# A change to a kernel

A Trainium2 kernel in raw Bass. Each change is traced through the code before it is run; then its result is given, and at the end why.

## The inputs

From the reference program:

~~~python
kernel_name = 'mk_perceiver_d4_seqx_r4_d2b91f'
~~~

The reference program's inputs, by name, type and shape:

~~~text
x: float32 [16, 64, 256]
ctx_1024: float32 [16, 256, 256]
mask_BxSxS2_ff0: float32 [16, 64, 256]
mask_BxS2_if0: int32 [16, 256]
mask_BxS2_bf0: bool [16, 256]
L0_xattn_ln_g: float32 [256]
L0_xattn_ln_b: float32 [256]
L0_xattn_cln_g: float32 [256]
L0_xattn_cln_b: float32 [256]
L0_xattn_Wq: float32 [256, 1024]
L0_xattn_Wkv: float32 [256, 128]
L0_xattn_Wout: float32 [1024, 256]
L0_xattn_W1: float32 [256, 2048]
L0_xattn_W2: float32 [1024, 256]
L0_attn_w_qkv: float32 [768, 256]
L0_attn_w_fc: float32 [256, 256]
L0_attn_b_fc: float32 [256]
L0_attn_gamma: float32 [256]
L0_attn_beta: float32 [256]
L0_ffn_gate_w: float32 [256, 8]
L0_ffn_c_fc: float32 [8, 256, 1024]
L0_ffn_fc_bias: float32 [8, 1, 1024]
L0_ffn_c_proj: float32 [8, 1024, 256]
L0_ffn_proj_bias: float32 [8, 1, 256]
L1_xattn_W: float32 [256, 256]
L1_xattn_b: float32 [256]
L1_attn_wq: float32 [256, 256]
L1_attn_wk_a: float32 [64, 256]
L1_attn_wk_b: float32 [256, 64]
L1_attn_wv_a: float32 [64, 256]
L1_attn_wv_b: float32 [256, 64]
L1_attn_wo: float32 [256, 256]
L1_ffn_ln1_w: float32 [256]
L1_ffn_ln1_b: float32 [256]
L1_ffn_w1: float32 [1024, 256]
L1_ffn_b1: float32 [1024]
L1_ffn_ln2_w: float32 [1024]
L1_ffn_ln2_b: float32 [1024]
L1_ffn_w2: float32 [256, 1024]
L1_ffn_b2: float32 [256]
L2_xattn_Wq: float32 [256, 256]
L2_xattn_bq: float32 [256]
L2_xattn_Wk: float32 [256, 256]
L2_xattn_bk: float32 [256]
L2_xattn_Wv: float32 [256, 256]
L2_xattn_bv: float32 [256]
L2_xattn_Wo: float32 [256, 256]
L2_xattn_bo: float32 [256]
L2_attn_k: float32 [2048, 256]
L2_attn_v: float32 [2048, 256]
L2_ffn_Wg: float32 [8, 256]
L2_ffn_W1: float32 [8, 256, 1024]
L2_ffn_b1: float32 [8, 1024]
L2_ffn_W2: float32 [8, 1024, 256]
L2_ffn_b2: float32 [8, 256]
L3_xattn_Wq: float32 [256, 64]
L3_xattn_bq: float32 [64]
L3_xattn_Wo: float32 [64, 256]
L3_xattn_bo: float32 [256]
L3_attn_Wi: float32 [256, 64]
L3_attn_bi: float32 [64]
L3_attn_conv_w: float32 [5, 64]
L3_attn_conv_b: float32 [64]
L3_attn_Wp: float32 [64, 64]
L3_attn_bp: float32 [64]
L3_attn_Wh: float32 [64, 3]
L3_attn_bh: float32 [3]
L3_attn_Wq: float32 [64, 64]
L3_attn_bq: float32 [64]
L3_attn_Wk: float32 [64, 64]
L3_attn_bk: float32 [64]
L3_attn_Wv: float32 [64, 64]
L3_attn_bv: float32 [64]
L3_attn_W1: float32 [256, 64]
L3_attn_b1: float32 [64]
L3_attn_W2: float32 [64, 64]
L3_attn_b2: float32 [64]
L3_attn_Wo: float32 [64, 256]
L3_attn_bo: float32 [256]
L3_ffn_Wg: float32 [8, 256]
L3_ffn_W1: float32 [8, 256, 1024]
L3_ffn_b1: float32 [8, 1024]
L3_ffn_W2: float32 [8, 1024, 256]
L3_ffn_b2: float32 [8, 256]
~~~

## The kernel

This version passes the check below. Parts that the changes do not touch are left out, as marked.

~~~python
from contextlib import ExitStack
from itertools import zip_longest
import concourse.bass as bass
from concourse import mybir
ALU = mybir.AluOpType
ACT = mybir.ActivationFunctionType
F32 = mybir.dt.float32
BF16 = mybir.dt.bfloat16
I32 = mybir.dt.int32
U32 = mybir.dt.uint32
AX = mybir.AxisListType.X
P = 128
BATCH, SEQ, KEYS, D = 16, 64, 256, 256
# ... lines 14 to 16 left out
HEADS, DH = 16, 16
DV = DH + 1
PAIRS = HEADS // 2
# ... lines 20 to 33 left out
CONSTS = [
    ("ident", P, (P,)), ("tri", P, (P,)), ("ones", P, (P,)), ("batch_ones", P, (P,)),
# ... lines 36 to 75 left out
def view(region, at, shape, parts=P):
# ... lines 77 to 83 left out
    at, out = 0, {}
# ... lines 85 to 90 left out
        self.region, self.at = region, 0
# ... lines 92 to 114 left out
SIGNALS = {
    "ctx": 16, "mask": 16, "ctxT": 16, "ctx64": 16,
    "tanh": 2, "hidden": 2, "gated": 2, "l0x kvs": 2, "l0x o": 2, "l0x o turned": 2, "l0x oT": 4, "l0a qk": 2,
# ... lines 118 to 130 left out
        self.free = [ctx.enter_context(nc.semaphore(f"signal{n}")) for n in range(count)]
# ... lines 132 to 142 left out
def build(nc, ctx, dram, out):
    def sb(name, shape, dt=F32):
        return ctx.enter_context(nc.sbuf_tensor(name, shape, dt))
# ... lines 146 to 160 left out
    PS = ctx.enter_context(nc.psum_tensor("PS", [P, 4096], F32))
    K = views(CONST, CONSTS)
    TURNED = [PS[:, 2048:2560], PS[:, 2560:3072]]
    RANKS, COUNTS = PS[:, 2048:2176], PS[:, 2560:2688]
    LOGITS = PS[:, 3584:3584 + TILES * EXPERTS]
    DOWN = [PS[:, 3072:3072 + D], PS[:, 3584:3584 + D]]
    ident = K["ident"]
    S = Signals(nc, ctx, 132)
# ... lines 169 to 177 left out
    class Lane:
        def __init__(self, n):
            self.n = n
            at = 2048 * n
            self.psS, self.psA, self.psO = PS[:, at:at + 1024], PS[:, at + 1024:at + 1536], PS[:, at + 1536:at + 2048]
# ... lines 183 to 185 left out
            self.maxes = sb(f"maxes{n}", [P, PAIRS])
            self.sums, self.recs = (sb(f"{x}{n}", [P, 2 * PAIRS]) for x in ("sums", "recs"))
# ... lines 188 to 190 left out
        def S(self, name):
            return S(f"lane {self.n}: {name}")
# ... lines 193 to 251 left out
        yield from statistics(L, c, [src for src, _ in sources])
# ... lines 253 to 271 left out
    def transpose_x_tensor(L, pe, tag):
        yield
        L.wait(pe, tag + " normed", 1)
        for c in range(DC):
            last = nc.tensor.transpose(L.psA[:, c * P:(c + 1) * P], L.XN[:, c * P:(c + 1) * P], ident)
        last.then_inc(L.S(tag + " turned"), 1)
    def transpose_x_scalar(L, act, tag):
        yield
        L.wait(act, tag + " turned", 1)
        nc.scalar.copy(L.XNT.rearrange("p c t -> p (c t)"), L.psA[:, 0:D]).then_inc(L.S(tag + " xnT"), 1)
    def units(nk):
        n = min(4, 512 // nk)
        return [(b, range(g, g + n)) for four in range(0, PAIRS, 4) for b in range(2) for g in range(four, four + 4, n)]
    def exps_of(nk):
        return 1 if nk == SEQ else min(4, 512 // nk)
    def half(region, u, n):
        return region[:, u % 2 * 512:u % 2 * 512 + n]
    def attention_tensor(L, pe, tag, nk, query, key, value, into, ready, between=None, ones=True):
# ... lines 290 to 292 left out
        def scores(u):
# ... lines 294 to 296 left out
            for n, p in enumerate(pairs):
                last = nc.tensor.matmul(half(L.psS, u, 512)[:, n * nk:(n + 1) * nk], query(b, p), key(b, p),
# ... lines 299 to 304 left out
        for u, (b, pairs) in enumerate(todo):
# ... lines 306 to 311 left out
            for i in range(len(pairs) * nkc):
                last = nc.tensor.transpose(half(L.psS, u, 512)[0:kc, i * P:(i + 1) * P],
                                           half(L.PR, u, 512)[:, i * kc:(i + 1) * kc], ident)
# ... lines 315 to 317 left out
            for n, p in enumerate(pairs):
                for s in range(2) if ones else (0,):
                    at, wide = (SEQ * s, SEQ) if ones else (0, P)
                    last = product(
                        into(b, p, s) if ones else into(b, p),
                        lambda c: half(L.PT, u, 512)[0:kc, (n * nkc + c) * P + at:(n * nkc + c) * P + at + wide],
                        lambda c: value(b, c, p, s), nkc)
            last.then_inc(L.S(tag + " mixed"), 1)
    def attention_vector(L, dve, c, tag, nk, mask, after=None):
# ... lines 327 to 329 left out
        def masked_maximum(u):
            yield
            L.wait(dve, tag + " scores", u + 1)
            src = half(L.psS, u, n * nk).rearrange("p (h k) -> p h k", k=nk)
            if mask is not None:
                sm = half(L.SM, u, n * nk).rearrange("p (h k) -> p h k", k=nk)
                c.do(nc.vector.tensor_tensor(sm, src, mask(todo[u][0]).unsqueeze(1).broadcast_to([P, n, nk]), ALU.add))
                src = sm
            c.do(nc.vector.tensor_reduce(of_unit(L.maxes, u), src, AX, ALU.max))
            if exps_of(nk) == 1:
                nc.vector.tensor_tensor(half(L.SM, u, n * nk).rearrange("p (h k) -> p h k", k=nk), src,
                                        of_unit(L.maxes, u).unsqueeze(2).broadcast_to([P, n, nk]), ALU.subtract)\
# ... lines 342 to 349 left out
    def attention_scalar(L, act, tag, nk, mask, after=None, ones=True):
# ... lines 351 to 353 left out
        src = L.psS if mask is None else L.SM
        def exps(u):
            yield
            L.wait(act, tag + " max", u + 1)
            if exps_of(nk) == 1:
                nc.scalar.activation(half(L.PR, u, n * nk), half(L.SM, u, n * nk), ACT.Exp)\
                    .then_inc(L.S(tag + " probs"), 1)
                return
            for p in range(n):
                at = u % 2 * 4 + p
                sums = {} if ones else {"accum_out": L.sums[:, u * n + p:u * n + p + 1]}
                nc.scalar.activation(half(L.PR, u, 512)[:, p * nk:(p + 1) * nk], half(src, u, 512)[:, p * nk:(p + 1) * nk],
                                     ACT.Exp, bias=L.maxes[:, at:at + 1], **sums).then_inc(L.S(tag + " probs"), 1)
        yield from exps(0)
        for u in range(len(todo)):
# ... lines 369 to 371 left out
            nc.scalar.copy(half(L.PT, u, m)[0:kc, :], half(L.psS, u, m)[0:kc, :]).then_inc(L.S(tag + " probsT"), 1)
# ... lines 373 to 376 left out
    def project_tensor(L, pe, tag, weight):
        yield
        L.wait(pe, tag + " o", 1)
        for i in range(DC):
            last = nc.tensor.transpose(L.psS[:, i * P:(i + 1) * P], L.OO[:, i * P:(i + 1) * P], ident)
        last.then_inc(L.S(tag + " o turned"), 1)
        yield
        L.wait(pe, tag + " oT", 1)
        product(L.psA[:, 0:D], lambda i: L.OT[:, i * P:(i + 1) * P], lambda i: weight[:, i, :], DC)\
            .then_inc(L.S(tag + " y"), 1)
    def divide_mix(L, dve, c, tag, nk):
# ... lines 388 to 390 left out
        yield from c.step(nc.vector.reciprocal(L.head_recs[:].unsqueeze(2), mixes[:, :, DH:DV]))
        nc.vector.tensor_tensor(L.OO[:, 0:D].rearrange("p (h d) -> p h d", d=DH), mixes[:, :, 0:DH],
                                L.head_recs[:].unsqueeze(2).broadcast_to([P, HEADS, DH]), ALU.mult)\
            .then_inc(L.S(tag + " o"), 1)
    def project_scalar(L, act, tag):
        yield
        L.wait(act, tag + " o turned", 1)
        nc.scalar.copy(L.OT[:, 0:D], L.psS[:, 0:D]).then_inc(L.S(tag + " oT"), 1)
    def residual(L, dve, c, tag, bias):
# ... lines 400 to 402 left out
        if bias is not None:
            yield from c.step(nc.vector.tensor_tensor(L.XT, L.XT, bias, ALU.add))
# ... lines 405 to 438 left out
    def norm_all_tensor(pe):
        for t in range(TILES):
# ... lines 441 to 443 left out
            for q in range(DC):
                last = nc.tensor.transpose(PS[:, t % 4 * 512 + q * P:t % 4 * 512 + (q + 1) * P],
                                           XN_ALL[:, t, q * P:(q + 1) * P], ident)
            last.then_inc(S("x turned"), 1)
    def norm_all_scalar(act):
        for t in range(TILES):
            act.wait_ge(S("x turned"), t + 1)
            nc.scalar.copy(XNT_ALL[:, :, t * P:(t + 1) * P],
                           PS[:, t % 4 * 512:t % 4 * 512 + D].rearrange("p (c t) -> p c t", t=P)).then_inc(S("xT out"), 1)
    def head_queries(L, c, src, tag):
        for blk in range(DC):
            for b in range(2):
                at = 8 * (2 * blk + b)
                nc.vector.tensor_tensor(
                    L.QBD[:, at:at + 8, :],
                    src[:, blk, 64 * b:64 * b + 64].unsqueeze(1).broadcast_to([P, 8, SEQ]),
                    K["headmask"].unsqueeze(2).broadcast_to([P, 8, SEQ]), ALU.mult)\
# ... lines 461 to 467 left out
    def head17(p, s):
        return slice((2 * p + s) * DV, (2 * p + s + 1) * DV)
# ... lines 470 to 490 left out
    with nc.Block(no_gpsimd_drain=True) as block:
# ... lines 492 to 498 left out
        def _(dve):
# ... lines 500 to 509 left out
            c.go(nc.vector.tensor_scalar(COUNTING[:], PS[:, 3584:3584 + P], -1.0, None, ALU.add))
# ... lines 511 to 513 left out
        def _(pe):
            pe.wait_ge(S("loaded"), 32)
            nc.tensor.matmul(PS[:, 3584:3584 + P], K["ones"], K["tri"], start=True, stop=True).then_inc(S("counting"), 1)
# ... lines 517 to 521 left out
    GROUPS, GROUP = 2, TILES // 2
    def bank(n):
        return PS[:, 512 * n:512 * n + 512]
    SCORES, TURNS, MIXES, SIDE = [bank(0), bank(1)], [bank(2), bank(3)], [bank(4), bank(5)], [bank(6), bank(7)]
    class Group:
        def __init__(self, g):
            cut = slice(GROUP * g, GROUP * (g + 1))
            self.tiles = range(GROUP * g, GROUP * (g + 1))
            self.cols = cut
            self.var, self.rstd, self.tmp, self.once = (x[:, cut] for x in (AllTiles.var, AllTiles.rstd, AllTiles.tmp,
                                                                            AllTiles.rstd_once))
            self.tokens = slice(GROUP * P * g, GROUP * P * (g + 1))
    GROUPS_OF_TILES = [Group(g) for g in range(GROUPS)]
    class Free:
# ... lines 536 to 540 left out
        def until(self, n, sem, count):
            self.reader[n] = sem, count
# ... lines 543 to 558 left out
    KTA, VALUES_A = work(TILES, 2 * KEYS), work(4 * TILES, 64)
    CTX, CTXT_A = ([work(4, D), work(4, D)] for _ in range(2))
    HH, HHT = ([work(HID), work(HID)] for _ in range(2))
    TANH = [work(512), work(512)]
    CTXT_A = [x.rearrange("p a b -> p (a b)").rearrange("p (c t) -> p c t", c=DC) for x in CTXT_A]
    again = Work(REGION[:, QTA.shape[1] * 512 + TILES * 512 + 4 * TILES * 64:])
    SMA, PRA, PTA = ([again(512), again(512)] for _ in range(3))
    OOA, OTA = ([again(512), again(512)] for _ in range(2))
    MAXES_A, SUMS_A, RECS_A = [again(2), again(2)], [again(16), again(16)], [again(8), again(8)]
    MASKS = [x.rearrange("p (b k) -> p b k", k=KEYS) for x in TANH]
    late = Work(REGION)
    XNA, QKT, V256 = late(TILES, D), late(4, TOKENS), late(TILES, D)
    SMZ, PRZ = late(TILES, SEQ), late(TILES, SEQ)
    OOZ, OTZ = late(TILES, D), late(TILES // 2, 512)
    MAXES_Z, SUMS_Z, RECS_Z, ROWS_Z = (late(TILES) for _ in range(4))
    UNITS_A = TILES * PAIRS
    def a2_load(sp):
# ... lines 576 to 583 left out
        for t in range(TILES):
            sp.wait_ge(S("gated"), 2 * TILES)
            if t >= 2:
                sp.wait_ge(S("l0x masked"), PAIRS * (t - 1))
            sp.dma_start(MASKS[t % 2].rearrange("p b k -> p (b k)"), stacked("mask_f", t)).then_inc(S(f"mask {t % 2}"), 16)
# ... lines 589 to 600 left out
    def a2_vector(dve):
# ... lines 602 to 617 left out
        norm_ctx(0)
        for t in range(TILES):
            gate(t, 0)
            if t + 1 < TILES:
                norm_ctx(t + 1)
            gate(t, 1)
            if t:
                add_ffn(t - 1)
        add_ffn(TILES - 1)
        def maximum(u):
            t = u // PAIRS
            if u % PAIRS == 0:
                dve.wait_ge(S(f"mask {t % 2}"), 16 * (t // 2 + 1))
            if u == 0:
                dve.wait_ge(S("ffn"), TILES)
                dve.wait_ge(S("l0x v"), TILES)
            dve.wait_ge(S("l0x scores"), u + 1)
# ... lines 635 to 641 stand in the diff
            nc.vector.tensor_scalar(MAXES_A[u % 2], MAXES_A[u % 2], -1.0, None, ALU.mult).then_inc(S("l0x max"), 1)
        def divide(t, r):
            dve.wait_ge(S("l0x mixed"), PAIRS * t + 4 * (r + 1))
            c.do(nc.vector.reciprocal(RECS_A[r], SUMS_A[t % 2][:, 8 * r:8 * r + 8]))
            if t:
                dve.wait_ge(S("l0x o turned"), 2 * (t - 1) + r + 1)
            nc.vector.tensor_tensor(OOA[r].rearrange("p (m d) -> p m d", d=64), MIXES[r].rearrange("p (m d) -> p m d", d=64),
                                    RECS_A[r].unsqueeze(2).broadcast_to([P, 8, 64]), ALU.mult).then_inc(S("l0x o"), 1)
        def add_attention(t):
            dve.wait_ge(S("l0x half y"), 2 * t + 2)
            nc.vector.tensor_tensor(X[:, t, :], X[:, t, :], SIDE[1][:, 0:D], ALU.add).then_inc(S("l0x x"), 1)
            dve.wait_ge(S("l0x x"), t + 1)
            c.go(nc.vector.bn_stats(AllTiles.bn[:, t, :], X[:, t, :]))
        def norm_for_l0a(g):
            if g == 0:
                dve.wait_ge(S("l0x scores"), UNITS_A)
            group_rstd(c, g)
# ... lines 659 to 661 left out
        for u in range(UNITS_A + PAIRS):
            t, n = u // PAIRS, u % PAIRS
# ... lines 664 to 674 left out
        def weights_of_l0a(g):
            cols = GROUPS_OF_TILES[g].cols
            sm, pr, ps = (x[:, cols, :] for x in (SMZ, PRZ, bank(g).rearrange("p (t k) -> p t k", k=SEQ)))
            wide = lambda x: x[:, cols].unsqueeze(2).broadcast_to([P, GROUP, SEQ])
            dve.wait_ge(S("l0a scores"), g + 1)
            c.do(nc.vector.tensor_reduce(MAXES_Z[:, cols], ps, AX, ALU.max))
            nc.vector.tensor_tensor(sm, ps, wide(MAXES_Z), ALU.subtract).then_inc(S("l0a max"), 1)
# ... lines 682 to 709 left out
    def a2_scalar(act):
# ... lines 711 to 720 left out
        def keep_hidden(t):
            for h in range(2):
# ... lines 723 to 725 left out
                nc.scalar.copy(HHT[t % 2][:, 512 * h:512 * h + 512], MIXES[h]).then_inc(S("hiddenT"), 1)
        def keep_ctx(t):
            for i in range(DC):
# ... lines 729 to 731 left out
                nc.scalar.copy(CTXT_A[t % 2][:, i, :], MIXES[i]).then_inc(S("ctxT"), 1)
        def keep_kv(t):
            act.wait_ge(S("l0x k"), t + 1)
            nc.scalar.copy(KTA[:, t, :], SIDE[1]).then_inc(S("l0x ks"), 1)
            act.wait_ge(S("l0x v"), t + 1)
            nc.scalar.copy(VALUES_A[:, 4 * t:4 * t + 4, :].rearrange("p j d -> p (j d)"), SIDE[1][:, 0:256])\
                .then_inc(S("l0x vs"), 1)
        keep_queries(0)
        keep_queries(1)
        for t in range(TILES):
            tanh(t, 0)
            if t:
                keep_hidden(t - 1)
            tanh(t, 1)
            keep_ctx(t)
            keep_kv(t)
        keep_hidden(TILES - 1)
        def exps(u):
            t, p = u // PAIRS, u % PAIRS
            act.wait_ge(S("l0x max"), u + 1)
            if u >= 2:
# ... lines 753 to 775 stand in the diff
                keep_turned(u - 1)
            if u < UNITS_A:
                exps(u)
            if n == 7 and t < TILES:
                keep_o(t, 0)
            if n == 3 and t:
                keep_o(t - 1, 1)
        def keep_xnT(g):
            for i in range(DC):
                act.wait_ge(S("l0a x turned"), DC * g + i + 1)
                nc.scalar.copy(XNT_ALL[:, i, GROUPS_OF_TILES[g].tokens], SIDE[i]).then_inc(S("l0a xnT"), 1)
        def keep_qkv(g):
            tokens = GROUPS_OF_TILES[g].tokens
            for j in range(4):
                act.wait_ge(S("l0a qk made"), 4 * g + j + 1)
                nc.scalar.mul(QKT[:, j, tokens], SIDE[j % 2], D ** -0.5 if j < 2 else 1.0).then_inc(S("l0a qk"), 1)
            for n in range(2):
                act.wait_ge(S("l0a v"), 2 * g + n + 1)
                t = GROUP * g + 2 * n
                nc.scalar.copy(V256[:, t:t + 2, :].rearrange("p t d -> p (t d)"), SIDE[n]).then_inc(S("l0a vs"), 1)
        def exp_of_l0a(g):
            act.wait_ge(S("l0a max"), g + 1)
            nc.scalar.activation(PRZ[:, GROUPS_OF_TILES[g].cols, :], SMZ[:, GROUPS_OF_TILES[g].cols, :], ACT.Exp)\
# ... lines 799 to 804 left out
        for n in range(TILES // 2):
            act.wait_ge(S("l0a o turned"), n + 1)
            nc.scalar.copy(OTZ[:, n, :], SIDE[0]).then_inc(S("l0a oT"), 1)
    def a2_tensor(pe):
        free = Free(pe)
        turned_kept = [None, None]
        def queries(g):
            for h in range(8):
# ... lines 813 to 815 left out
                free.until(h % 2, S("l0x q"), 8 * g + h + 1)
# ... lines 817 to 823 left out
        def turn_hidden(t):
            for h in range(2):
# ... lines 826 to 828 left out
                for i in range(4):
                    at = 512 * h + i * P
                    last = nc.tensor.transpose(MIXES[h][:, i * P:(i + 1) * P], HH[t % 2][:, at:at + P], ident)
                last.then_inc(S("hidden turned"), 1)
                turned_kept[h] = S("hiddenT"), 2 * t + h + 1
        def turn_ctx(t):
            pe.wait_ge(S("ctx normed"), t + 1)
            for i in range(DC):
                if turned_kept[i]:
                    pe.wait_ge(*turned_kept[i])
                for j in range(4):
                    last = nc.tensor.transpose(MIXES[i][:, j * P:(j + 1) * P], CTX[t % 2][:, j, i * P:(i + 1) * P], ident)
                last.then_inc(S("ctx turned"), 1)
                turned_kept[i] = S("ctxT"), DC * t + i + 1
        def down(t):
# ... lines 844 to 847 left out
            free.until(0, S("ffn x"), t + 1)
# ... lines 849 to 852 left out
        def values(t):
# ... lines 854 to 857 left out
            last.then_inc(S("l0x v"), 1)
            free.until(1, S("l0x vs"), t + 1)
        pe.wait_ge(A_LOADED[1], 16)
        queries(0)
        queries(1)
        pe.wait_ge(A_LOADED[2], 16)
        for t in range(TILES):
            hidden(t, 0)
            if t:
                turn_hidden(t - 1)
            hidden(t, 1)
            turn_ctx(t)
            if t:
                down(t - 1)
            keys(t)
            values(t)
        turn_hidden(TILES - 1)
# ... lines 875 to 885 stand in the diff
        def turn(u):
            pe.wait_ge(S("l0x probs"), 2 * u + 2)
            if u >= 2:
                pe.wait_ge(S("l0x probsT"), u - 1)
            for i in range(4):
                last = nc.tensor.transpose(TURNS[u % 2][:, i * P:(i + 1) * P], PRA[u % 2][:, i * P:(i + 1) * P], ident)
# ... lines 892 to 919 stand in the diff
                           first=(r == 0), last_=(r == 1))
            last.then_inc(S("l0x half y"), 1)
            if r == 1:
                free.until(1, S("l0x x"), t + 1)
        pe.wait_ge(S("l0x q"), 16)
        pe.wait_ge(S("l0x vs"), TILES)
        pe.wait_ge(S("ffn x"), TILES)
        scores(0)
        scores(1)
        for u in range(UNITS_A + PAIRS):
            t, n = u // PAIRS, u % PAIRS
            if u < UNITS_A:
                turn(u)
            if u + 2 < UNITS_A:
                scores(u + 2)
            if 1 <= u <= UNITS_A:
# ... lines 936 to 946 stand in the diff
                pe.wait_ge(S("l0a normed"), t + 1)
            for i in range(DC):
                free.wait(i)
                for n, t in enumerate(GROUPS_OF_TILES[g].tiles):
                    last = nc.tensor.transpose(SIDE[i][:, n * P:(n + 1) * P], XNA[:, t, i * P:(i + 1) * P], ident)
                last.then_inc(S("l0a x turned"), 1)
                free.until(i, S("l0a xnT"), DC * g + i + 1)
        def qkv(g):
            pe.wait_ge(S("l0a xnT"), DC * (g + 1))
            tokens = GROUPS_OF_TILES[g].tokens
            for j in range(4):
                free.wait(j % 2)
                product(SIDE[j % 2], lambda i: A["l0a_wqkv"][:, i, j * P:(j + 1) * P], lambda i: XNT_ALL[:, i, tokens], DC)\
                    .then_inc(S("l0a qk made"), 1)
                free.until(j % 2, S("l0a qk"), 4 * g + j + 1)
            for n in range(2):
                free.wait(n)
# ... lines 964 to 968 left out
                free.until(n, S("l0a vs"), 2 * g + n + 1)
# ... lines 970 to 984 left out
        for n in range(TILES // 2):
            pe.wait_ge(S("l0a o"), 2 * n + 2)
            free.wait(0)
            for m in range(2):
                for i in range(DC):
                    at = (DC * m + i) * P
                    last = nc.tensor.transpose(SIDE[0][:, at:at + P], OOZ[:, 2 * n + m, i * P:(i + 1) * P], ident)
            last.then_inc(S("l0a o turned"), 1)
            free.until(0, S("l0a oT"), n + 1)
            pe.wait_ge(S("l0a oT"), n + 1)
# ... lines 995 to 999 left out
            free.until(1, S("l0a added"), 2 * n + 2)
# ... lines 1001 to 1027 left out
    def experts(layer, turn, capacity, softmax_first, early_params=(), late_params=None, side=None, ahead=None, store_output=False):
# ... lines 1029 to 1062 left out
        wide = lambda x: x.unsqueeze(2).broadcast_to([P, x.shape[1], EXPERTS])
# ... lines 1064 to 1086 left out
        with nc.Block(no_gpsimd_drain=True) as block:
            @block.sync
            def _(sp):
# ... lines 1090 to 1111 left out
                for n in range(blocks):
# ... lines 1113 to 1124 left out
                    if late_params and 1 <= n < 5:
                        name, at, params = late_params
                        cut = width(params) // 4
                        sp.dma_start(PARAM[:, at + (n - 1) * cut:at + n * cut], dram[name][:, (n - 1) * cut:n * cut])\
# ... lines 1129 to 1161 left out
            def _(pe):
                def turn_x(t, base):
# ... lines 1164 to 1166 left out
                    for q in range(DC):
                        last = nc.tensor.transpose(bank(t % 4)[:, q * P:(q + 1) * P], XN_ALL[:, t, q * P:(q + 1) * P], ident)
# ... lines 1169 to 1182 left out
                def turn_slots(n):
# ... lines 1184 to 1186 left out
                    for u, (at, m) in enumerate(parts):
                        for q in range(DC):
                            last = nc.tensor.transpose(TURNS5[q][:, at:at + m], ROWS[n % 2][0:m, u, q * P:(q + 1) * P],
                                                       ident[0:m, 0:m])
# ... lines 1191 to 1218 left out
                def turn_y(n):
# ... lines 1220 to 1222 left out
                    for u, (at, m) in enumerate(parts):
                        for q in range(DC):
                            last = nc.tensor.transpose(y_at(u, m)[:, q * P:(q + 1) * P], YT[n % 2][:, q, at:at + m], ident)
# ... lines 1226 to 1250 left out
            def _(act):
                def keep_x(t, base):
                    act.wait_ge(S("x turned"), base + t + 1)
                    nc.scalar.copy(XNT_ALL[:, :, t * P:(t + 1) * P],
                                   bank(t % 4)[:, 0:D].rearrange("p (c t) -> p c t", t=P)).then_inc(S("xT out"), 1)
                def keep_down(n):
                    if n >= 2:
                        act.wait_ge(S("y turned"), (n - 1) * n_parts)
                    for q in range(DC):
                        act.wait_ge(S("down"), DC * n + q + 1)
                        nc.scalar.copy(YT[n % 2][:, q, :], DOWNS[q][:, 0:size]).then_inc(S("yT"), 1)
# ... lines 1262 to 1264 left out
                if softmax_first:
                    nc.scalar.activation(VALUES, VALUES, ACT.Exp).then_inc(S("exp"), 1)
                else:
                    nc.scalar.activation(A8, A8, ACT.Exp).then_inc(S("exp"), 1)
                for n in range(blocks):
# ... lines 1270 to 1272 left out
                    for j in range(HB):
                        k = n * HB + j
                        act.wait_ge(S("up"), k + 1)
                        nc.scalar.activation(HT[n % 2][:, j, :], UPS[k % 3][:, 0:size], ACT.Gelu, bias=B1[n % 2][:, j:j + 1])\
# ... lines 1277 to 1284 left out
            def _(dve):
                c = Chain(dve, S("vector"))
                flat = lambda x: x.rearrange("p n e -> p (n e)")
                def route():
# ... lines 1289 to 1316 left out
                    for k in range(2):
                        c.go(nc.vector.tensor_tensor(
                            CHOICE[:, k * TILES:(k + 1) * TILES, :],
                            K["experts"].unsqueeze(1).broadcast_to([P, TILES, EXPERTS]),
                            INDEXF[:, :, k:k + 1].broadcast_to([P, TILES, EXPERTS]), ALU.is_equal))
# ... lines 1322 to 1349 left out
                    else:
# ... lines 1351 to 1360 left out
                        c.do(nc.vector.tensor_tensor(BELOW, UP_TO.unsqueeze(1).broadcast_to([P, blocks, EXPERTS]),
# ... lines 1362 to 1364 left out
                    c.do(nc.vector.tensor_tensor(RANK, RANK, BASE.unsqueeze(1).broadcast_to([P, 2 * TILES, EXPERTS]), ALU.add))
# ... lines 1366 to 1406 left out
                def add_choice(t, k):
                    if k == 0:
                        dve.wait_ge(S(f"fetched {t}"), 16)
                    else:
                        dve.wait_ge(S("half weighted"), t + 1)
                    nc.vector.scalar_tensor_tensor(X[:, t, :], FETCHED[:, t, k, :], WEIGHT[:, k * TILES + t:k * TILES + t + 1],
                                                   X[:, t, :], ALU.mult, ALU.add)\
                        .then_inc(S("weighted" if k else "half weighted"), 1)
# ... lines 1415 to 1450 left out
    class BesideL0Experts(NoSideWork):
# ... lines 1452 to 1454 left out
        def vector_first(self, dve, c):
            c.go(nc.vector.tensor_copy(IDB[:], ident))
# ... lines 1457 to 1491 left out
    UP = [PS[:, 0:1024], PS[:, 1024:2048]]
# ... lines 1493 to 1496 left out
    VALUES_APART = work(TILES, 2 * PAIRS, 2 * DV)
# ... lines 1498 to 1503 left out
    SM, PR, PT = ([work(512), work(512)] for _ in range(3))
# ... lines 1505 to 1520 left out
    def b2_pool(pool):
        def keys_apart(u, name):
            t, blk = u // 2, u % 2
            for b in range(2):
                nc.gpsimd.tensor_tensor(
                    KEYS_APART[t % 2][:, 2 * blk + b, :, :],
                    KT[:, blk, t * P + SEQ * b:t * P + SEQ * (b + 1)].unsqueeze(1).broadcast_to([P, 8, SEQ]),
                    K["headmask"].unsqueeze(2).broadcast_to([P, 8, SEQ]), ALU.mult).then_inc(S(name), 1)
# ... lines 1529 to 1531 left out
        for s in range(2):
            other = slice(DV * (1 - s), DV * (2 - s))
# ... lines 1534 to 1554 left out
    class Stream:
        def __init__(self, tag, scale, biased):
            self.tag, self.scale, self.biased = tag, scale, biased
        def S(self, name):
            return S(f"{self.tag} {name}")
        def maximum(self, dve, c, u):
            ps, sm = (x[u % 2].rearrange("p (h k) -> p h k", k=SEQ) for x in (SCORES, SM))
# ... lines 1562 to 1565 left out
            nc.vector.tensor_tensor(sm, ps, MAXES[u % 2].unsqueeze(2).broadcast_to([P, 8, SEQ]), ALU.subtract)\
                .then_inc(self.S("max"), 1)
        def divide(self, dve, c, t):
            mixes = MIXES[t % 2][:, 0:HEADS * DV].rearrange("p (h d) -> p h d", d=DV)
            dve.wait_ge(self.S("mixed"), 2 * t + 2)
            c.do(nc.vector.reciprocal(RECS[t % 2].unsqueeze(2), mixes[:, :, DH:DV]))
            if t >= 2:
                dve.wait_ge(self.S("o turned"), t - 1)
            nc.vector.tensor_tensor(OO[t % 2].rearrange("p (h d) -> p h d", d=DH), mixes[:, :, 0:DH],
                                    RECS[t % 2].unsqueeze(2).broadcast_to([P, HEADS, DH]), ALU.mult)\
# ... lines 1576 to 1583 left out
        def exp(self, act, u):
# ... lines 1585 to 1587 left out
            nc.scalar.activation(PR[u % 2], SM[u % 2], ACT.Exp, scale=self.scale).then_inc(self.S("probs"), 1)
        def keep_turned(self, act, u):
# ... lines 1590 to 1592 left out
            nc.scalar.copy(PT[u % 2], TURNS[u % 2]).then_inc(self.S("probsT"), 1)
        def keep_o(self, act, t):
            act.wait_ge(self.S("o turned"), t + 1)
            if t >= 2:
                act.wait_ge(self.S("y"), t - 1)
            nc.scalar.copy(OT[t % 2], SIDE[0][:, 0:D]).then_inc(self.S("oT"), 1)
        def turn(self, pe, u):
# ... lines 1600 to 1602 left out
            for i in range(4):
                last = nc.tensor.transpose(TURNS[u % 2][:, i * P:(i + 1) * P], PR[u % 2][:, i * P:(i + 1) * P], ident)
            last.then_inc(self.S("turned"), 1)
        def mix(self, pe, u):
# ... lines 1607 to 1610 left out
            for n in range(4):
                p = 4 * blk + n
                for b in range(2):
                    last = nc.tensor.matmul(MIXES[t % 2][SEQ * b:SEQ * (b + 1), 2 * DV * p:2 * DV * (p + 1)],
# ... lines 1615 to 1617 left out
        def turn_o(self, pe, free, t):
            pe.wait_ge(self.S("o"), t + 1)
            free.wait(0)
            for i in range(DC):
                last = nc.tensor.transpose(SIDE[0][:, i * P:(i + 1) * P], OO[t % 2][:, i * P:(i + 1) * P], ident)
            last.then_inc(self.S("o turned"), 1)
            free.until(0, self.S("oT"), t + 1)
        def project(self, pe, free, weight, t):
            pe.wait_ge(self.S("oT"), t + 1)
            free.wait(1)
            product(SIDE[1][:, 0:D], lambda i: OT[t % 2][:, i * P:(i + 1) * P], lambda i: weight[:, i, :], DC)\
                .then_inc(self.S("y"), 1)
            free.until(1, self.S("x"), t + 1)
# ... lines 1631 to 1745 left out
    def b2_scalar(act):
        def keep_job(g, j):
            if j == 0:
                for i in range(DC):
                    act.wait_ge(S("l1a x turned"), 2 * g + i + 1)
                    nc.scalar.copy(XNT_ALL[:, i, GROUPS_OF_TILES[g].tokens], SIDE[i]).then_inc(S("l1a xnT"), 1)
# ... lines 1752 to 1754 left out
            if j < 2:
                nc.scalar.copy((KA, VA)[j][:, tokens], SIDE[j][0:64, :]).then_inc(S("l1a latents"), 1)
            elif kind in "kq":
                nc.scalar.copy((KT if kind == "k" else QT)[:, n, tokens], SIDE[n]).then_inc(S("l1a " + kind), 1)
# ... lines 1759 to 1769 left out
        def keep_q1(t):
# ... lines 1771 to 1773 left out
            nc.scalar.copy(Q1T[t % 2], SIDE16[t % 2][:, 0:D]).then_inc(S("l1f q1T"), 1)
# ... lines 1775 to 1782 left out
        def keep_q2(t):
# ... lines 1784 to 1786 left out
            nc.scalar.copy(Q2T[t % 2], SIDE16[t % 2]).then_inc(S("l1f q2T"), 1)
        for g, group in enumerate(GROUPS_OF_TILES):
# ... lines 1789 to 1792 left out
            for n, t in enumerate(group.tiles):
# ... lines 1794 to 1796 left out
                nc.scalar.activation(Q2[t % 2], HIDDEN[t], ACT.Identity, bias=K["round"][:, 1:2]).then_inc(S("l1f q2"), 1)
# ... lines 1798 to 1801 left out
        free = Free(pe)
# ... lines 1803 to 1932 left out
    E = views(PARAM[:, width(PARAMS_B):], PARAMS_E)
# ... lines 1934 to 1948 left out
    def e2_load(sp):
        sp.dma_start(RAW_B, dram["mask_b"].rearrange("(t p) k -> p t k", p=P)).then_inc(S("mask"), 16)
# ... lines 1951 to 1954 left out
    def e2_pool(pool):
        for n in range(2):
            nc.gpsimd.memset(VALUES[n], 1.0).then_inc(S("ones"), 1)
        pool.wait_ge(S("mask"), 16)
        for t in range(TILES):
            if t >= 2:
                pool.wait_ge(S("l2x masked"), PAIRS * (t - 1))
            nc.gpsimd.tensor_scalar(KEYMASK[t % 2].rearrange("p b k -> p (b k)"), RAW_B[:, t, :], -1e9, None, ALU.mult)\
                .then_inc(S("l2x keymask"), 1)
            for blk in range(DC):
                pool.wait_ge(S("l2x q"), DC * (t // GROUP) + blk + 1)
                if t >= 2:
                    pool.wait_ge(S("l2x scores"), PAIRS * (t - 2) + 4 * (blk + 1))
                for b in range(2):
                    at = 8 * (2 * blk + b)
                    nc.gpsimd.tensor_tensor(
                        QUERIES_APART[t % 2][:, at:at + 8, :],
                        QT2[:, blk, t * P + SEQ * b:t * P + SEQ * (b + 1)].unsqueeze(1).broadcast_to([P, 8, SEQ]),
                        K["headmask"].unsqueeze(2).broadcast_to([P, 8, SEQ]), ALU.mult).then_inc(S("l2x queries"), 1)
    def e2_vector(dve):
# ... lines 1975 to 1982 left out
        def keep_values(t, b):
            if b == 0:
                dve.wait_ge(S("ones"), t % 2 + 1)
                if t >= 2:
                    dve.wait_ge(S("l2x mixed"), PAIRS * (t - 1))
# ... lines 1988 to 1993 left out
        def maximum(u):
# ... lines 1995 to 2000 left out
            sm = SM2[u % 2].rearrange("p (b k) -> p b k", k=KEYS)
            nc.vector.tensor_tensor(sm, SCORES[u % 2].rearrange("p (b k) -> p b k", k=KEYS), KEYMASK[t % 2], ALU.add)\
                .then_inc(S("l2x masked"), 1)
            dve.wait_ge(S("l2x masked"), u + 1)
            c.do(nc.vector.tensor_reduce(MAXES2[u % 2], sm, AX, ALU.max))
            nc.vector.tensor_scalar(MAXES2[u % 2], MAXES2[u % 2], -1.0, None, ALU.mult).then_inc(S("l2x max"), 1)
        def divide(t):
            mixes = MIXES[t % 2][:, 0:HEADS * DV].rearrange("p (h d) -> p h d", d=DV)
            dve.wait_ge(S("l2x mixed"), PAIRS * (t + 1))
# ... lines 2010 to 2057 left out
    def e2_scalar(act):
        def keep_keys(t, i):
            act.wait_ge(S("l2x k"), DC * t + i + 1)
            if t >= 2:
                act.wait_ge(S("l2x scores"), PAIRS * (t - 1))
            nc.scalar.activation(KT2[t % 2][:, i, :], SIDE[i], ACT.Identity, bias=E["l2x_bk"][:, i:i + 1])\
                .then_inc(S("l2x ks"), 1)
        def keep_xnT(g, i, tag, ps):
            act.wait_ge(S(tag + " x turned"), DC * g + i + 1)
            nc.scalar.copy(XNT_ALL[:, i, GROUPS_OF_TILES[g].tokens], ps).then_inc(S(tag + " xnT"), 1)
        def exps(u):
# ... lines 2069 to 2071 left out
            for b in range(2):
                cut = slice(b * KEYS, (b + 1) * KEYS)
                nc.scalar.activation(PR2[u % 2][:, cut], SM2[u % 2][:, cut], ACT.Exp, bias=MAXES2[u % 2][:, b:b + 1])\
                    .then_inc(S("l2x probs"), 1)
        def keep_turned(u):
# ... lines 2077 to 2079 left out
            nc.scalar.copy(PT2[u % 2], TURNS[u % 2]).then_inc(S("l2x probsT"), 1)
        def keep_o(t):
            act.wait_ge(S("l2x o turned"), t + 1)
            if t >= 2:
                act.wait_ge(S("l2x y"), t - 1)
            nc.scalar.copy(OT2[t % 2], SIDE[0][:, 0:D]).then_inc(S("l2x oT"), 1)
        for i in range(DC):
            keep_keys(0, i)
        for g in range(GROUPS):
            for i in range(DC):
                keep_xnT(g, i, "l2x", SIDE[i])
            for i in range(DC):
                act.wait_ge(S("l2x q made"), DC * g + i + 1)
                nc.scalar.activation(QT2[:, i, GROUPS_OF_TILES[g].tokens], SIDE[i], ACT.Identity,
                                     bias=E["l2x_bq"][:, i:i + 1]).then_inc(S("l2x q"), 1)
# ... lines 2095 to 2107 left out
        for t in range(TILES):
# ... lines 2109 to 2118 left out
            for q in (0, 2):
                act.wait_ge(S("l2a gelu turned"), 4 * t + q + 1)
                nc.scalar.copy(GATED_T[:, 512 * q:512 * (q + 1)], TURNS_E[(4 * t + q) % 3]).then_inc(S("l2a gT by scalar"), 1)
    def e2_tensor(pe):
        free = Free(pe)
# ... lines 2124 to 2157 left out
        def scores(u):
# ... lines 2159 to 2162 left out
            if u >= 2:
                pe.wait_ge(S("l2x masked"), u - 1)
# ... lines 2165 to 2191 left out
        def turn_o(t):
            pe.wait_ge(S("l2x o"), t + 1)
            free.wait(0)
            for i in range(DC):
                last = nc.tensor.transpose(SIDE[0][:, i * P:(i + 1) * P], OO2[t % 2][:, i * P:(i + 1) * P], ident)
            last.then_inc(S("l2x o turned"), 1)
            free.until(0, S("l2x oT"), t + 1)
        def project(t):
            pe.wait_ge(S("l2x oT"), t + 1)
            free.wait(1)
            product(SIDE[1][:, 0:D], lambda i: OT2[t % 2][:, i * P:(i + 1) * P], lambda i: E["l2x_wo"][:, i, :], DC)\
                .then_inc(S("l2x y"), 1)
            free.until(1, S("l2x x"), t + 1)
# ... lines 2205 to 2306 left out
        def S(self, name):
            return S(f"l3a of group {self.g}: {name}")
# ... lines 2309 to 2326 left out
    def c2_vector(dve):
        c = Chain(dve, S("vector"))
        nc.vector.tensor_scalar(HALF_BH, C["l3a_bh"], 0.5, None, ALU.mult).then_inc(S("l3a half bh"), 1)
# ... lines 2330 to 2332 left out
        dve.wait_ge(S("l3a bias product"), 1)
        nc.vector.tensor_tensor(BIAS1, C["l3a_b1"], bank(7)[0:64, 0:1], ALU.add).then_inc(S("l3a bias"), 1)
# ... lines 2335 to 2368 left out
    def recurrence_vector(R, dve, c):
        wide = lambda x: x.unsqueeze(2).broadcast_to([P, GROUP, SEQ])
        for step in range(2):
# ... lines 2372 to 2377 left out
            nc.vector.tensor_tensor(R.V.rearrange("p (b d) -> p b d", d=64), R.banks[3][0:64, :].rearrange("p (b d) -> p b d", d=64),
                                    C["l3a_bv"].unsqueeze(1).broadcast_to([64, 8, 64]), ALU.add).then_inc(R.S("values"), 1)
# ... lines 2380 to 2420 left out
    def c2_scalar(act):
# ... lines 2422 to 2425 left out
        for u in range(LAST):
            if u < TILES:
# ... lines 2428 to 2430 left out
                nc.scalar.activation(KT3[u % 2], bank(u % 2)[0:64, :], ACT.Identity, bias=C["l3x_bqc"]).then_inc(S("l3x ks"), 1)
            t = u - 2
            if 0 <= t < TILES:
# ... lines 2434 to 2436 left out
                nc.scalar.copy(PT3[t % 2], bank(5)[:, 0:KEYS]).then_inc(S("l3x probsT"), 1)
# ... lines 2438 to 2445 left out
            if 0 <= t < TILES:
# ... lines 2447 to 2449 left out
                nc.scalar.copy(OT3[t % 2], bank(2)[0:64, 0:P]).then_inc(S("l3x oT"), 1)
        for g, group in enumerate(GROUPS_OF_TILES):
            for i in range(DC):
                act.wait_ge(S("l3a x turned"), DC * g + i + 1)
                nc.scalar.copy(XNT_ALL[:, i, group.tokens], bank(4 * g + i)).then_inc(S("l3a xnT"), 1)
        act.wait_ge(S("l3a half bh"), 1)
        act.wait_ge(S("l3a bias"), 1)
        in_turn(*(recurrence_scalar(R, act) for R in RECURRENCES))
    def recurrence_scalar(R, act):
        yield
        act.wait_ge(R.S("input product"), 1)
        nc.scalar.activation(R.H, R.banks[2][0:64, :], ACT.Identity, bias=C["l3a_bi"]).then_inc(R.S("h"), 1)
        for step in range(2):
            yield
            act.wait_ge(R.S("qk"), 2 * step + 1)
            nc.scalar.activation(R.QT, R.banks[0][0:64, :], ACT.Identity, bias=C["l3a_bq"]).then_inc(R.S("qks"), 1)
            act.wait_ge(R.S("qk"), 2 * step + 2)
            nc.scalar.activation(R.KT, R.banks[1][0:64, :], ACT.Identity, bias=C["l3a_bk"]).then_inc(R.S("qks"), 1)
            yield
            act.wait_ge(R.S("gate product"), step + 1)
            nc.scalar.activation(R.GATED, R.banks[2][0:64, :], ACT.Tanh, scale=0.5, bias=HALF_BH).then_inc(R.S("gate"), 1)
# ... lines 2471 to 2477 left out
            nc.scalar.copy(R.PICKS_T, R.banks[1][0:64, :]).then_inc(R.S("weightsT"), 1)
            yield
            act.wait_ge(R.S("summed"), step + 1)
            nc.scalar.copy(R.PICKED, R.banks[2][0:64, :]).then_inc(R.S("picked"), 1)
            yield
            act.wait_ge(R.S("up"), step + 1)
            nc.scalar.activation(R.ACTIVE, R.banks[0][0:64, :], ACT.Tanh, bias=BIAS1).then_inc(R.S("tanh"), 1)
    def c2_tensor(pe):
        pe.wait_ge(PARAMS_LOADED, 48)
        free = Free(pe, 8)
        nc.tensor.matmul(bank(7)[0:64, 0:1], C["l3a_w1"][:, 1, :], C["l3a_convb"], start=True, stop=True)\
            .then_inc(S("l3a bias product"), 1)
# ... lines 2490 to 2494 left out
        for u in range(LAST):
# ... lines 2496 to 2539 left out
            if 0 <= t < TILES:
                pe.wait_ge(S("l3x o"), t + 1)
                free.wait(2)
                nc.tensor.transpose(bank(2)[0:64, 0:P], OO3[t % 2], ident).then_inc(S("l3x o turned"), 1)
                free.until(2, S("l3x oT"), t + 1)
            t = u - 5
            if 0 <= t < TILES:
                pe.wait_ge(S("l3x oT"), t + 1)
# ... lines 2548 to 2763 left out
~~~

## The check

Each version is built for the chip and then run in the instruction-level simulator with its race detector on. The run must end, and the outputs must be finite and agree with the reference within bounds. A version can fail by a data race, a semaphore race, a deadlock, NaN or inf, wrong values, a read of memory that it has not written, or a refusal by the build. The simulator fills memory that was never written with NaN and refuses most reads of bytes that still belong to an earlier tile.

## Change 1, to the kernel above

~~~diff
--- before.py
+++ after.py
@@ -635,7 +635,8 @@
             if u >= 2:
                 dve.wait_ge(S("l0x probs"), 2 * (u - 1))
             sm = SMA[u % 2].rearrange("p (b k) -> p b k", k=KEYS)
-            nc.vector.tensor_tensor(sm, SCORES[u % 2].rearrange("p (b k) -> p b k", k=KEYS), MASKS[t % 2], ALU.add)\
+            mask = MASKS[t % 2][:, u % PAIRS // 4, :].unsqueeze(1).broadcast_to([P, 2, KEYS])
+            nc.vector.tensor_tensor(sm, SCORES[u % 2].rearrange("p (r k) -> p r k", k=KEYS), mask, ALU.add)\
                 .then_inc(S("l0x masked"), 1)
             dve.wait_ge(S("l0x masked"), u + 1)
             c.do(nc.vector.tensor_reduce(MAXES_A[u % 2], sm, AX, ALU.max))
@@ -753,23 +754,22 @@
                 act.wait_ge(S("l0x probs turned"), u - 1)
             if p % 4 == 0 and t >= 2:
                 act.wait_ge(S("l0x o"), 2 * (t - 2) + p // 4 + 1)
-            for b in range(2):
-                cut, n = slice(b * KEYS, (b + 1) * KEYS), 8 * (p // 4) + 4 * b + p % 4
-                nc.scalar.activation(PRA[u % 2][:, cut], SMA[u % 2][:, cut], ACT.Exp, bias=MAXES_A[u % 2][:, b:b + 1],
+            for r in range(2):
+                cut, n = slice(r * KEYS, (r + 1) * KEYS), 8 * (p // 4) + 4 * r + p % 4
+                nc.scalar.activation(PRA[u % 2][:, cut], SMA[u % 2][:, cut], ACT.Exp, bias=MAXES_A[u % 2][:, r:r + 1],
                                      accum_out=SUMS_A[t % 2][:, n:n + 1]).then_inc(S("l0x probs"), 1)
         def keep_turned(u):
             act.wait_ge(S("l0x probs turned"), u + 1)
             if u >= 2:
                 act.wait_ge(S("l0x mixed"), u - 1)
             nc.scalar.copy(PTA[u % 2], TURNS[u % 2]).then_inc(S("l0x probsT"), 1)
-        def keep_o(t, r):
-            act.wait_ge(S("l0x o turned"), 2 * t + r + 1)
+        def keep_o(t, b):
+            act.wait_ge(S("l0x o turned"), 2 * t + b + 1)
             if t:
-                act.wait_ge(S("l0x half y"), 2 * (t - 1) + r + 1)
-            for j in range(2):
-                nc.scalar.copy(OTA[r][:, j * D:(j + 1) * D].rearrange("p (s b q) -> p b s q", s=2, b=2),
-                               SIDE[0][:, j * D:(j + 1) * D].rearrange("p (b s q) -> p b s q", b=2, s=2))\
-                    .then_inc(S("l0x oT"), 1)
+                act.wait_ge(S("l0x half y"), 2 * t)
+            for r in range(2):
+                nc.scalar.copy(OTA[r].rearrange("p (n b q) -> p n b q", b=2, q=SEQ)[:, :, b, :],
+                               SIDE[0][:, r * D:(r + 1) * D].rearrange("p (n q) -> p n q", q=SEQ)).then_inc(S("l0x oT"), 1)
         for u in range(UNITS_A + PAIRS):
             t, n = u // PAIRS, u % PAIRS
             if 1 <= u <= UNITS_A:
@@ -875,11 +875,11 @@
         down(TILES - 1)
         def scores(u):
             t, p = u // PAIRS, u % PAIRS
-            r, k = p // 4, p % 4
+            b, k = p // 4, p % 4
             if u >= 2:
                 pe.wait_ge(S("l0x masked"), u - 1)
-            for b in range(2):
-                last = nc.tensor.matmul(SCORES[u % 2][:, b * KEYS:(b + 1) * KEYS],
+            for r in range(2):
+                last = nc.tensor.matmul(SCORES[u % 2][:, r * KEYS:(r + 1) * KEYS],
                                         QTA[64 * r:64 * r + 64, 2 * t + b, 2 * k:2 * k + 2, :].rearrange("p h t -> p (h t)"),
                                         KTA[64 * r:64 * r + 64, t, b * KEYS:(b + 1) * KEYS], start=True, stop=True)
             last.then_inc(S("l0x scores"), 1)
@@ -892,28 +892,27 @@
             last.then_inc(S("l0x probs turned"), 1)
         def mix(u):
             t, p = u // PAIRS, u % PAIRS
-            r, k = p // 4, p % 4
+            b, k = p // 4, p % 4
             pe.wait_ge(S("l0x probsT"), u + 1)
             if k == 0 and t:
-                pe.wait_ge(S("l0x o"), 2 * (t - 1) + r + 1)
-            for b in range(2):
+                pe.wait_ge(S("l0x o"), 2 * (t - 1) + b + 1)
+            for r in range(2):
                 for m in range(2):
                     for s in range(2):
-                        at = (2 * b + m) * P + SEQ * s
-                        last = nc.tensor.matmul(MIXES[r][SEQ * s:SEQ * (s + 1), 64 * (4 * b + k):64 * (4 * b + k + 1)],
+                        at = (2 * r + m) * P + SEQ * s
+                        last = nc.tensor.matmul(MIXES[b][SEQ * s:SEQ * (s + 1), 64 * (4 * r + k):64 * (4 * r + k + 1)],
                                                 PTA[u % 2][:, at:at + SEQ], VALUES_A[:, 4 * t + 2 * b + m, :],
                                                 start=(m == 0), stop=(m == 1))
             last.then_inc(S("l0x mixed"), 1)
-        def turn_o(t, r):
-            pe.wait_ge(S("l0x o"), 2 * t + r + 1)
+        def turn_o(t, b):
+            pe.wait_ge(S("l0x o"), 2 * t + b + 1)
             free.wait(0)
             for i in range(4):
-                j, b = i // 2, i % 2
-                last = nc.tensor.transpose(SIDE[0][:, i * P:(i + 1) * P], OOA[r][:, (2 * b + j) * P:(2 * b + j + 1) * P], ident)
+                last = nc.tensor.transpose(SIDE[0][:, i * P:(i + 1) * P], OOA[b][:, i * P:(i + 1) * P], ident)
             last.then_inc(S("l0x o turned"), 1)
-            free.until(0, S("l0x oT"), 2 * (2 * t + r + 1))
+            free.until(0, S("l0x oT"), 2 * (2 * t + b + 1))
         def project(t, r):
-            pe.wait_ge(S("l0x oT"), 2 * (2 * t + r + 1))
+            pe.wait_ge(S("l0x oT"), 4 * (t + 1))
             if r == 0:
                 free.wait(1)
             last = product(SIDE[1][:, 0:D], lambda i: OTA[r][:, i * P:(i + 1) * P], lambda i: A["l0x_wout"][:, 4 * r + i, :], 4,
@@ -936,11 +935,11 @@
                 mix(u - 1)
             if n == 6 and t < TILES:
                 turn_o(t, 0)
-            if n == 0 and t:
-                project(t - 1, 0)
             if n == 2 and t:
                 turn_o(t - 1, 1)
             if n == 4 and t:
+                project(t - 1, 0)
+            if n == 5 and t:
                 project(t - 1, 1)
         def turn_normed(g):
             for t in GROUPS_OF_TILES[g].tiles:
~~~

### Trace

1. The diff, hunk by hunk.
- Vector `maximum(u)`: one batch row of `MASKS[t % 2]`, broadcast over two column halves of the `SCORES[u % 2]` bank, written to `SMA[u % 2]`.
- Scalar `exps`: the halves become r; columns of `SUMS_A[t % 2]` are renamed.
- Scalar `keep_o(t, b)`: the wait on "l0x half y" becomes `2 * t`; each call writes one b slice of both `OTA[0]` and `OTA[1]`.
- Tensor `scores`: b is fixed per unit, r is the inner loop, so `QTA`/`KTA` partitions `64 * r` change inside one unit and one bank.
- Tensor `mix`, `turn_o`, `project`: `MIXES[b]` with columns `4 * r + k`; transposes in plain order; `project` waits for "l0x oT" 4 * (t + 1).
- Tensor main loop: `project(t - 1, 0)` moves from n == 0 to n == 4, and `project(t - 1, 1)` from n == 4 to n == 5.

2. Mask index. `u % PAIRS // 4` groups left to right: u = 0 gives 0, u = 5 gives 1, u = 15 gives 1. `scores` uses `b, k = p // 4, p % 4`, so the batch agrees. `unsqueeze(1).broadcast_to([P, 2, KEYS])` has the shape of `sm` (512 columns as 2 by 256). Score partitions are (head of pair, token), and the old mask carried batch in its middle axis, so each half of the unit needs the same batch row. The instruction has one PSUM input and one SBUF input, which the Trainium skill allows. The mask reload still waits for "l0x masked" `PAIRS * (t - 1)`, and the increments remain one per unit. This closes.

3. Sums and mix columns. For p = 5, r = 1: n = 8 + 4 + 1 = 13. `divide(t, 1)` reads `SUMS_A[t % 2][:, 8:16]`, so this is m = 5 there. `mix` writes `MIXES[1]` columns 64 * (4 * 1 + 1), also m = 5. For p = 0 the pairs are n = 0 and 4, and columns m = 0 and 4. Reuse of the sums waits for "l0x o" 2 * (t - 2) + p // 4 + 1, the divide that read that half. This closes.

4. Values and mix. Half r of `PTA` holds transposed probabilities at blocks 2r + m, for keys of batch b in chunk m. The value index `4 * t + 2 * b + m` follows b. Each accumulation pair m = 0, 1 is finished before the next start in the same quadrants, and s writes partitions 64s to 64s + 63. Output [64, 64] matches the slice. `MIXES[b]` reuse waits for "l0x o" 2 * (t - 1) + b + 1. This closes.

5. Transposition layout. `OOA[b]` columns are (r, k, d). Block i of 128 columns is r = i // 2, j = i % 2, with k = 2j and 2j + 1. `SIDE[0]` columns r * 256 onward are (j, s, q), so n = 2j + s, which `keep_o` puts at n * 128 + b * 64 + q of `OTA[r]`. The old copy gave j * 256 + s * 128 + b * 64 + q, the same address. So `project(t, r)` with weights `4 * r + i` reads the same layout. Values agree.

6. `OTA` reuse and counts. `keep_o` increments "l0x oT" twice per call: keep_o(0, 0) ends at 2, keep_o(0, 1) at 4, keep_o(1, 0) at 6, and for t = 7 at 30 and 32 if `TILES` is 8 (16 times 64 rows over 128 partitions). `project(t, r)` waits for 4 * (t + 1): both slices present. `keep_o(1, 0)` waits for "l0x half y" 2, both projections of tile 0. `free.until(0, ...)` gives 2 * (2 * t + b + 1), the matching pair. This closes.

7. Does the later projection make a cycle? Tensor at tile 1 runs `turn_o(0, 1)` at n = 2, `project(0, 0)` at n = 4, `project(0, 1)` at n = 5, `turn_o(1, 0)` at n = 6. Scalar runs `keep_o(0, 1)` at n = 3, before these projections need it, and `keep_o(1, 0)` at n = 7, after them. These two queues agree.
Vector is the open side: `add_attention(t)` waits for "l0x half y" 2 * t + 2. `project(t - 1, 1)` now follows `turn(8t + 5)`, which needs that unit's maximum. A call of `add_attention` before `maximum(8t + 5)` would close a cycle. The calls stand in left-out lines 664 to 674, so this stays undecided.

8. Scores on the PE array. The old unit ran two matmuls with one r and two b: both operands at the same start partition 64r, hence one row tile. The new unit runs
`for r in range(2):` with `SCORES[u % 2][:, r * KEYS:(r + 1) * KEYS]`, `QTA[64 * r:64 * r + 64, ...]`, `KTA[64 * r:64 * r + 64, ...]`.
For u = 0: r = 0 has contraction rows 0 to 63, writing bank 0 columns 0 to 255, all 128 partitions. r = 1 has rows 64 to 127, writing bank 0 columns 256 to 511, the same four quadrants. `SCORES` is `[bank(0), bank(1)]`, each one 512-column bank.

9. Does anything keep those two writes apart? The Trainium skill's PSUM page says that different row tiles cannot access the same PSUM bank at the same time, that software must synchronise them, and that two such writes into one bank and quadrant raise a collision. It counts disjoint columns as no protection. The TensorE page says that matmuls sliced at different row groups run concurrently, with starts about 4 ns apart, although starts and ends are in program order. Queue order therefore does not separate their accesses.
Only the second matmul carries `.then_inc(S("l0x scores"), 1)`, and no `wait_ge` stands between the two. The wait for "l0x masked" u - 1 is before the loop and concerns the previous reader of the bank. So the question does not close: the pair is unordered in one bank.

10. Frequency. The pair recurs in every unit: u = 1 does it in bank 1, a middle unit u = 20 in bank 0 with b = 1, the last u = 63 in bank 1. In the old code r changed only between u = 3 and u = 4, or u = 7 and u = 8, where the bank changes as well. That alternation protected the neighbours; in the new code r = 1 of unit u and r = 0 of unit u + 1 also lie in different banks, and units two apart, which share a bank, are ordered by the wait for "l0x masked" before the loop, so only the pair inside a unit conflicts.

11. Column tiles in `mix` differ in s but write disjoint partitions, and their row tile is the full 128 rows of `PTA`; the skill permits different column tiles in one bank. No second fault there.

12. Weighing. The layout, masks, sums and counts all close. The possible cycle through `add_attention` rests on unseen lines and would come only at tile 1. The bank conflict in `scores(0)` is met at the very first unit, with printed lines and nothing ordering the two writes. The forecast is a PSUM bank conflict between two row tiles, provided that the check watches TensorE against itself; otherwise a pass is the likeliest alternative.

Verdict before the run: it fails with a data race (chance of passing: 27 in 100).

### Result

The version failed with a data race.

~~~text
PsumBankConflict: PSUM bank conflict (core 0): PE WRITE(PS) and the earlier PE WRITE(PS) both use PSUM bank 0, partitions 0-31, and nothing orders them: the earlier instruction is PE instruction #386 and engine PE is only synchronized with PE instructions through #385. PSUM collision: two Tensor Engine matmuls from different row tiles (stationary operands at SBUF partitions 0 and 64, tiling mode 64x128) write the same PSUM bank quadrant (partitions 0-127 and 0-127) without ordering. The PE array runs different row tiles of one tiling mode concurrently; on trn2 this is NRT error 1004 (PSUM_COLLISION) at 4 or more fp32 columns per matmul and silently wrong sums at 1-2 columns.
Prior Instruction I-2841 :  PE Matmult wait:S[signal12]>=8 out=[dt.float32@PS_set:[[4096, 128], [1, 256]]] in=[dt.float32@work_set+8192:[[24160, 64], [1, 256]], dt.float32@work_set:[[24160, 64], [1, 128]]] start_tensor_calc=True stop_tensor_calc=True tile_size=(64, 128) tile_position=(0, 0) 
Current Instruction I-2842 :  PE Matmult out=[dt.float32@PS_set+256:[[4096, 128], [1, 256]]] in=[dt.float32@work_set+1554432:[[24160, 64], [1, 256]], dt.float32@work_set+1546240:[[24160, 64], [1, 128]]] start_tensor_calc=True stop_tensor_calc=True tile_size=(64, 128) tile_position=(64, 0)  update:S[signal15]++1
~~~

## Trying a fix

Step 9 already found this fault: the two matmuls of `scores(0)` are the message's I-2841 and I-2842, at tile positions (0, 0) and (64, 0), writing `PS` columns 0 and 256 onward of bank 0. A repair must make the second wait for the first's completion; a signal of its own leaves all "l0x scores" counts alone.

~~~diff
--- before.py
+++ after.py
@@ -166,5 +166,5 @@
     DOWN = [PS[:, 3072:3072 + D], PS[:, 3584:3584 + D]]
     ident = K["ident"]
-    S = Signals(nc, ctx, 132)
+    S = Signals(nc, ctx, 133)
     PARAMS_LOADED = ctx.enter_context(nc.semaphore("params_loaded"))
     A_LOADED = [ctx.enter_context(nc.semaphore(f"params_a_loaded{n}")) for n in range(3)]
@@ -880,7 +880,11 @@
                 pe.wait_ge(S("l0x masked"), u - 1)
             for r in range(2):
+                if r == 1:
+                    pe.wait_ge(S("l0x half scores"), u + 1)
                 last = nc.tensor.matmul(SCORES[u % 2][:, r * KEYS:(r + 1) * KEYS],
                                         QTA[64 * r:64 * r + 64, 2 * t + b, 2 * k:2 * k + 2, :].rearrange("p h t -> p (h t)"),
                                         KTA[64 * r:64 * r + 64, t, b * KEYS:(b + 1) * KEYS], start=True, stop=True)
+                if r == 0:
+                    last.then_inc(S("l0x half scores"), 1)
             last.then_inc(S("l0x scores"), 1)
         def turn(u):
~~~

The r = 0 matmul of unit u raises the new signal to u + 1, and r = 1 waits for that, so every pair is ordered; the next increment follows the wait. The wait needs only an earlier matmul and adds no cycle. Risks are the signal pool, enlarged by one because its allocation is not printed, and the possible cycle through `add_attention` that the first fault may have hidden. Both look unlikely, so a pass is expected. Chance of passing: 80 in 100.

The patched version passed the check.

The run confirms that a wait for the r = 0 matmul's completion cures the fault; the patched version was not run on a chip. The text before the run says that a repair must add such a wait, which is too strict: writing the two halves to different banks would also keep the row tiles apart. Only the overlap of the two row tiles inside a unit is given up, and every part of the change stays. The step from 132 to 133 guesses at the left-out allocation of signals, and no run tested it alone, so it is not proven necessary. No other printed place of the change needs the same mending.

## Why change 1 failed

The deciding rule is on the Trainium skill's PSUM page: different row tiles must not write one bank quadrant at the same time, and disjoint columns give no protection. In the passing kernel r was fixed for the unit and the inner loop ran over b, so both matmuls shared a row tile. A chip would be harmed: that page measured error 1004 at four or more columns, and these matmuls have 256.

The trace in hindsight. The forecast was right. Steps 8 and 9 decided it. Step 10 is false in one sentence: "In the old code r changed only between u = 3 and u = 4, or u = 7 and u = 8" is literally wrong, since with `r, k = p // 4, p % 4` r changes at every fourth unit, also between u = 11 and u = 12. The conclusion stands, because each such change also switches bank, and units two apart, which share a bank, are ordered by the wait for "l0x masked" before the loop. Step 7 rested on left-out lines; the patched version leaves the projection order alone and passed, so no such deadlock arose there. Step 12's doubt whether TensorE is checked against itself is settled by the message.

To carry over. When a change reorders a matmul loop so that the operands' start partition varies inside it, check that matmuls from different row tiles of one tiling mode with no wait or explicit drain between them do not write the same quadrant of one PSUM bank; different columns are not enough.
